# A change to a kernel

A Trainium2 kernel in raw Bass. Each change is traced through the code before it is run; then its result is given, and at the end why.

## The inputs

The reference program's inputs, by name, type and shape:

~~~text
x: float32 [4, 1024, 512]
ctx_1024: float32 [4, 1024, 512]
L0_xattn_Wq: float32 [512, 512]
L0_xattn_Wk: float32 [512, 512]
L0_xattn_Wv: float32 [512, 512]
L0_xattn_bv: float32 [512]
L0_xattn_Wo: float32 [512, 512]
L0_xattn_bo: float32 [512]
L0_ffn_controller: float32 [512, 32, 4]
L0_ffn_f1: float32 [512, 32, 4, 32]
L0_ffn_bias: float32 [32, 4, 32]
L0_ffn_f2: float32 [32, 4, 32, 512]
~~~

## The kernel

This version passes the check below. Parts that the changes do not touch are left out, as marked.

~~~python
from contextlib import ExitStack
import concourse.bass as bass
from concourse import mybir
F32 = mybir.dt.float32
F32R = mybir.dt.float32r
BF16 = mybir.dt.bfloat16
ALU = mybir.AluOpType
ACT = mybir.ActivationFunctionType
AX = mybir.AxisListType
P = 128
B, S, D = 4, 1024, 512
H, HD = 16, 32
HG = 4
NG = H // HG
T = B * S
CH = 512
NCH = T // CH
KD = D // P
TT = CH // P
E, ES = 32, 4
NE = E * ES
F = 32
GT = E
NGR = T // GT
E4 = NE // 4
# ... lines 26 to 31 stand in the diff
    m = Plan()
    m.q_hi = nc.dram_tensor("q_hi", (NG, P, T), F32).ap()
# ... lines 34 to 39 stand in the diff
    m.x2 = nc.dram_tensor("x_mid", (T, D), F32).ap()
    m.xn = nc.dram_tensor("x_mid_norm", (T, D), F32).ap()
# ... lines 42 to 173 stand in the diff
                body(0, True, False)
                with act.Fori(1, NCH - 1) as c:
                    body(c, False, False)
                body(NCH - 1, False, True)
            @block.vector
            def _(dve):
# ... lines 180 to 249 stand in the diff
                with dve.Fori(1, NCH - 1) as c:
                    body(c, False, False)
# ... lines 252 to 303 stand in the diff
    STEPS = [(0, 0), (0, 3), (0, 1), (0, 2)] + [(1, j) for j in (4, 0, 5, 1, 6, 2, 7, 3)]
    NS = len(STEPS)
    SPAN = [(max(CH * sh, P * j), CH * (sh + 1) - max(CH * sh, P * j)) for sh, j in STEPS]
    TOGETHER = [CH // w if w <= CH // 2 else 1 for _, w in SPAN]
    UNITS = [HG // n for n in TOGETHER]
    UNIT0 = [sum(UNITS[:k]) for k in range(NS + 1)]
    DIAG = [k for k, (sh, j) in enumerate(STEPS) if P * j >= CH * sh]
    CHUNKS = [(h, i, 0, (i + 1) * P, True) for h in range(HG) for i in range(ST // 2)]
    EARLY = len(CHUNKS)
    for h in range(HG):
        for i in range(ST // 2, ST):
            CHUNKS.append((h, i, 0, CH, False))
            CHUNKS.append((h, i, CH, (i + 1) * P - CH, True))
    NC = len(CHUNKS)
    TRIED = [sum(c[3] for c in CHUNKS[:n] if c[4]) for n in range(NC + 1)]
    SINGLE = 3
    GROUPS = [[[k] for k in range(NS)] if it < SINGLE else [[k, k + 1] for k in range(0, NS, 2)] for it in range(NIT)]
    LEFT = [21, 12, 5] + [0] * (NIT - 3)
    TURN_LATE = [3, 3, 2] + [0] * (NIT - 3)
    PROLOGUE = NC - LEFT[0]
    SLOTS_P = 4
    MASK0 = {k: sum(UNITS[i] for i in DIAG[:n]) for n, k in enumerate(DIAG)}
    MASKS = sum(UNITS[k] for k in DIAG)
    FULL = [k for k, (sh, j) in enumerate(STEPS) if P * j < CH * sh]
# ... lines 328 to 332 left out
    TURN_SLOT = 2
# ... lines 334 to 340 left out
    def plan():
        length = [3.44 * SPAN[k][1] / CH + 0.4 + 4 * max(0.12, SPAN[(k + 1) % NS][1] / 2400) for k in range(NS)]
        takes, turn_early = [], []
        for it in range(NIT):
            long = [sum(length[k] for k in group) if it < SINGLE else 1.0 for group in GROUPS[it]]
            last, stop = len(long) - 1, TURN_LATE[it]
# ... lines 347 to 353 left out
            room = [sum(long[stop:i + 1]) / sum(long[stop:]) for i in range(len(long))]
# ... lines 355 to 364 left out
    TAKES, TURN_EARLY = plan()
    BEFORE, total = {}, PROLOGUE
    for it in range(NIT):
        for g in range(len(GROUPS[it])):
            BEFORE[it, g] = total
            total += TAKES[it][g]
    RINGS = {}
    with ExitStack() as ctx:
        def sb(name, shape, dt):
# ... lines 374 to 388 stand in the diff
        mx_l = sb("mx_l", [P, HG * ST // 2], F32)
        m_row = [sb(f"m_row{i}", [HG * ST // 2, P], F32R) for i in range(2)]
        o_sb = sb("o_sb", [P, 2, CH], F32)
        d_sb = sb("d_sb", [P, 2, CH], F32)
        d_t = sb("d_t", [P, 2, NB, 32], F32)
        r_t = sb("r_t", [P, 2, NB], F32)
        r_sb = sb("r_sb", [P, 2, CH], F32)
        o_n = sb("o_n", [P, 2, CH], F32)
# ... lines 397 to 408 stand in the diff
        joined = sem("joined")
        step_done = sem("step_done")
        values_done = sem("values_done")
        mx_filled = sem("mx_filled")
        mx_read = sem("mx_read")
# ... lines 414 to 420 left out
        spread = sem("spread")
# ... lines 422 to 435 left out
        for it in range(NIT):
            for g in range(len(GROUPS[it])):
                first = sum(portions(TAKES[it][g], 2 * HG)[:TURN_SLOT])
                if it < SINGLE and g == TURN_LATE[it]:
                    place("turn", 2 * it + 1)
                if g == TURN_EARLY[it]:
                    place("turn", 2 * it + 2)
                for n in range(TAKES[it][g]):
                    if n == first and it >= SINGLE and g == TURN_LATE[it]:
                        place("turn", 2 * it + 1)
# ... lines 446 to 481 stand in the diff
                                 o_n[:, half]).then_inc(o_stored[half], 16)
                def place_row(turn):
                    it, late = turn // 2, turn % 2
                    sp.wait_ge(m_row_ready, turn + 1)
                    sp.dma_start(qs[it % SLOTS][R:R + 1, late].rearrange("p h s -> p (h s)").bitcast(F32),
                                 m_row[late][:].bitcast(F32)).then_inc(m_placed, 16)
                place_row(0)
                load(sp, 1)
                for it in range(NIT):
                    place_row(2 * it + 1)
                    if it > 0:
                        store(it - 1, 1)
                    if it >= SINGLE and it + 1 < NIT:
# ... lines 495 to 500 stand in the diff
                    store(it, 0)
                store(NIT - 1, 1)
                for half in range(2):
                    sp.wait_ge(o_stored[half], 16 * NIT)
            @block.gpsimd
            def _(pool):
                for i in range(SLOTS):
                    pool.memset(ks[i][R:R + 1].bitcast(F32), 1.0).then_inc(row_ready, 1)
                pool.wait_ge(row_ready, SLOTS)
                pool.wait_ge(const_in, 48)
                def mask(it, k):
                    e0, m = ident[:, 0:1], TOGETHER[k]
                    for u in range(UNITS[k]):
                        pool.wait_ge(exp_done, it * UNIT0[NS] + UNIT0[k] + u + 1)
                        if STEPS[k][1] == 0:
                            pool.tensor_tensor(pt[:, k % SLOTS_P, u, 0:1], e0, e0, ALU.mult)
                            part = pt[:, k % SLOTS_P, u, 1:P]
                            pool.affine_select(part, part, [[1, P - 1]], ALU.is_ge, 0.0, base=0,
                                               channel_multiplier=-1).then_inc(masked, 1)
                        else:
                            part = pt[:, k % SLOTS_P, u * m:(u + 1) * m, 0:P]
                            pool.affine_select(part, part, [[0, m], [1, P]], ALU.is_ge, 0.0, base=-1,
                                               channel_multiplier=-1).then_inc(masked, 1)
                def join(it, n):
                    if n == 1 and it > 0:
                        pool.wait_ge(step_done, it * NS)
                    for h in range(HG):
                        pool.wait_ge(exp_done, it * UNIT0[NS] + UNIT0[FULL[n]] + h + 1)
                        if n > 1:
                            pool.wait_ge(joined, (it * JOINS + n - 2) * HG + h + 1)
                        first = pt[:, FULL[0] % SLOTS_P, h] if n == 1 else p_sum[:, h]
                        pool.tensor_tensor(p_sum[:, h], first, pt[:, FULL[n] % SLOTS_P, h], ALU.add).then_inc(joined, 1)
                def divide(it, half):
                    pool.wait_ge(spread, it * 2 + half + 1)
                    pool.wait_ge(o_read, (it * 2 + half) * 2 + 2)
                    if it > 0:
                        pool.wait_ge(o_stored[half], it * 16)
                    pool.tensor_tensor(o_n[:, half], o_sb[:, half], r_sb[:, half], ALU.mult).then_inc(divided, 1)
                for it in range(NIT):
                    for k in DIAG:
                        mask(it, k)
                        if k in (4, 8):
                            half = 1 if k == 4 else 0
# ... lines 544 to 549 left out
            def _(dve):
                dve.memset(ones[:], 1.0).then_inc(const_ready, 1)
                dve.memset(ban[:, 0:CH - P], 0.0).then_inc(const_ready, 1)
                dve.wait_ge(const_in, 48)
                dve.wait_ge(const_ready, 2)
                def invert(it, half):
                    n = it * 2 + half
                    dve.wait_ge(o_read, n * 2 + 2)
                    dve.transpose(d_t[:, half].rearrange("p b c -> p (b c)"), d_sb[:, half]).then_inc(d_turned, 1)
                    dve.wait_ge(d_turned, n + 1)
                    dve.reciprocal(r_t[:, half], d_t[:, half, :, 0]).then_inc(inverted, 1)
# ... lines 561 to 563 left out
                    dve.transpose(r_sb[:, half], r_t[:, half].unsqueeze(2).broadcast_to([P, NB, 32])
                                  ).then_inc(spread, 1)
                def maximum(n):
# ... lines 567 to 576 left out
                    if diag:
                        dve.tensor_tensor_reduce(tried[:, TRIED[c]:TRIED[c] + w], got, ban0[:] if i == 0 else ban[:, CH - w:CH],
                                                 1.0, -3e38, ALU.add, ALU.max, to[:, col:col + 1]).then_inc(mx_read, 1)
# ... lines 580 to 588 left out
                for it in range(NIT):
                    for g in range(len(GROUPS[it])):
                        if g in inversions(it):
                            half = inversions(it)[g]
# ... lines 593 to 598 left out
            def _(act):
                def negate(turn):
                    it, late = turn // 2, turn % 2
# ... lines 602 to 747 left out
def route(nc, a, m, keep):
    NT = T // P
    GQ = P // GT
    CHAIN = 7
    XR = 3
    MID, END = 2, 3
    with ExitStack() as ctx:
        def sb(name, shape, dt):
            return ctx.enter_context(nc.sbuf_tensor(name, shape, dt))
        def sem(name):
            return ctx.enter_context(nc.semaphore(name))
# ... lines 759 to 763 left out
        ident = sb("ident3", [P, P], F32)
# ... lines 765 to 770 left out
        xn = sb("xn3", [P, XR, D], F32)
        xn_t = sb("xn_t", [P, 2, KD, P], F32)
        stats = sb("stats3", [P, 6], F32)
        mv = sb("mv3", [P, 2], F32)
        ve = sb("ve3", [P, 1], F32)
        half = sb("half_ve3", [P, 1], F32)
        sd = sb("sd3", [P, 1], F32)
        r0 = sb("r03", [P, 1], F32)
        r1 = sb("r13", [P, 1], F32)
        rstd = sb("rstd3", [P, 1], F32)
        best = sb("best", [P, GQ], F32)
        pick_t = sb("pick_t", [P, XR, P], F32)
        bank = ctx.enter_context(nc.psum_tensor("p3_bank", [P, 8, 512], F32))
        A, TB, LB, DB = 0, 2, 4, 6
        const_in = sem("c3_in")
# ... lines 786 to 796 left out
        chain = sem("chain3")
        sd_done = sem("sd3_done")
        xn_done = sem("xn3_done")
        turned = sem("turned")
# ... lines 801 to 924 left out
                def link(i, n, ins):
                    ins.then_inc(chain, 1)
                    dve.wait_ge(chain, i * CHAIN + n)
# ... lines 928 to 959 left out
                def moments(i):
                    dve.wait_ge(chain, i * CHAIN + 1)
                    dve.bn_aggr(mv[:], stats[:]).then_inc(chain, 1)
# ... lines 963 to 1034 left out
def experts(nc, a, m, kept):
    NT = T // P
    GQ = P // GT
    TS = 4
    SETS = NT // TS
    EQ = 4
    NQ = E4 // EQ
    UT = 4
    XR, SR = 3, 4
    HALVES = 2
    DH = D // HALVES
    UNITS = B * HALVES
    CHUNKS = DH // P
# ... lines 1048 to 1051 left out
    RING = 3
    ONCE = 32
    SUM = 2 * RING
    SUMS = [(h * CHUNKS + ch, b * 2 + w) for b in range(B) for h in range(HALVES) for ch in range(CHUNKS) for w in range(2)]
    with ExitStack() as ctx:
        def sb(name, shape, dt):
            return ctx.enter_context(nc.sbuf_tensor(name, shape, dt))
        def sem(name):
            return ctx.enter_context(nc.semaphore(name))
# ... lines 1061 to 1065 left out
        bank = ctx.enter_context(nc.psum_tensor("p4_bank", [P, 8, 512], F32))
# ... lines 1067 to 1075 left out
        hi_done = sem("xd_hi_done")
        lo_done = sem("xd_lo_done")
# ... lines 1078 to 1084 left out
        x_in = [sem(f"x4_in{i}") for i in range(XR)]
# ... lines 1086 to 1089 left out
        turned = sem("y_turned")
# ... lines 1091 to 1099 left out
        with nc.Block() as block:
# ... lines 1101 to 1167 left out
            def _(act):
# ... lines 1169 to 1176 left out
                def activate(n):
                    act.wait_ge(inner_done, (KD - 1) * NQ + n + 1)
                    part = inner[:, n * EQ:(n + 1) * EQ]
# ... lines 1180 to 1215 left out
            def _(dve):
                def add_up(k, n):
                    part = inner[:, n * EQ:(n + 1) * EQ]
                    got = bank[:, n].rearrange("p (e g) -> p e g", e=EQ)
                    dve.wait_ge(hidden, k * NQ + n + 1)
                    if k == 0:
                        dve.tensor_tensor(part, got, bias[:, n * EQ:(n + 1) * EQ].unsqueeze(2).broadcast_to([P, EQ, NGR]),
                                          ALU.add).then_inc(inner_done, 1)
                    else:
                        dve.wait_ge(inner_done, (k - 1) * NQ + n + 1)
                        dve.tensor_tensor(part, got, part, ALU.add).then_inc(inner_done, 1)
                def turn(u, ch):
# ... lines 1228 to 1233 left out
                    ins.then_inc(turned, 1)
# ... lines 1235 to 1246 left out
            def _(pe):
                def gather(k, n):
                    if k > 0:
                        pe.wait_ge(lo_done, (k - 1) * SETS + n + 1)
# ... lines 1251 to 1255 left out
                    for t in range(TS):
                        i = n * TS + t
                        for x in (x_hi, x_lo):
                            for g in range(GQ):
                                part = slice(g * GT, (g + 1) * GT)
                                mm = pe.matmul(bank[:, n % 2 * GQ + g, t * NE:(t + 1) * NE], x[part, i], pick_tok[part, i],
                                               start=x is x_hi, stop=x is x_lo, tile_position=(g * GT, 0))
                    mm.then_inc(gathered, 1)
                def layer_one(k):
# ... lines 1265 to 1268 left out
                    for n in range(NQ):
                        for e in range(EQ):
                            for q in range(4):
                                es = e * IDX + n // 2 * 8 + q // 2 * 4 + n % 2 * 2 + q % 2
                                mm = pe.matmul(bank[q * F:(q + 1) * F, n, e * NGR:(e + 1) * NGR],
                                               f1[:, k % 2, es * F:(es + 1) * F], disp[:, es], start=True, stop=True,
                                               tile_position=(0, q * F), skip_group_check=True)
                        mm.then_inc(hidden, 1)
                def make(u, pair):
# ... lines 1278 to 1284 left out
                    else:
                        pe.wait_ge(inner_done, (KD - 1) * NQ + n * 2 + 2)
                    for i in range(2):
                        for q in range(qp * 2, qp * 2 + 2):
                            part = slice(q * F, (q + 1) * F)
                            for c in range(4):
                                e = (mp * 2 + i) * 4 + c
                                mm = pe.matmul(bank[c * GT:(c + 1) * GT, n % RING * 2 + q % 2, i * DH:(i + 1) * DH],
                                               inner[part, e, b * GT:(b + 1) * GT], f2[e // PIECE][part, e % PIECE, h * DH:(h + 1) * DH],
                                               start=True, stop=True, tile_position=(q * F, c * GT), skip_group_check=True)
                    mm.then_inc(made, 1)
                def combine(u, ch):
                    for w in range(2):
                        v = (u * CHUNKS + ch) * 2 + w
                        if v == 0:
                            pe.wait_ge(pick_in, 16 * 4)
                            pe.wait_ge(inner_done, KD * NQ)
                        if w == 0:
                            pe.wait_ge(turned, u * CHUNKS + ch + 1)
                        if v >= 2:
                            pe.wait_ge(sum_kept, v - 1)
                        for n in range(UT):
                            i = SUMS[v][1] * UT + n
                            for g in range(GQ):
                                mm = pe.matmul(bank[g * GT:(g + 1) * GT, SUM + v % 2, n * P:(n + 1) * P],
                                               pick[:, i, g * GT:(g + 1) * GT], y_rows[ch][:, ((w * UT + n) * GQ + g) // 2, :, g % 2],
                                               start=True, stop=True, tile_position=(0, g * GT))
                        mm.then_inc(summed, 1)
# ... lines 1313 to 1318 left out
                for u in range(UNITS):
                    for pair in range(PAIRS):
                        if u + 1 < UNITS:
                            make(u + 1, pair)
                        if pair == 1 and u > 0:
                            combine(u - 1, 1)
                        if pair == 4:
# ... lines 1326 to 1333 stand in the diff
        keep = Plan()
        keep.inner = sb("inner", [P, E4, NGR], F32)
        keep.pick_at = nc.sbuf_base
        keep.pick_tok = sb("pick_tok", [P, T // P, NE], F32R)
        keep.x_hi_at = nc.sbuf_base
        keep.x_hi = sb("x_hi", [P, T // P, P], F32R)
        keep.x_lo_at = nc.sbuf_base
        keep.x_lo = sb("x_lo", [P, T // P, P], F32R)
        keep.f1_at = nc.sbuf_base
# ... lines 1343 to 1345 left out
        keep.raw_in = ctx.enter_context(nc.semaphore("xn_raw_in"))
        route(nc, a, m, keep)
        experts(nc, a, m, keep)
def layout(**inputs):
    import numpy as np
    def arr(x):
        return np.ascontiguousarray(np.asarray(x))
    i = inputs
    ctx = arr(i["ctx_1024"])
    r = np.arange(P)
    ban = np.where(r[:, None] >= r[None, :], np.float32(MASKED), np.float32(0))
    ban0 = ban.copy()
    ban0[0, 0] = 0.0
# ... lines 1359 to 1364 stand in the diff
        "wo_t": arr(arr(i["L0_xattn_Wo"]).T),
        "bv": arr(i["L0_xattn_bv"]),
        "bo": arr(i["L0_xattn_bo"]),
        "controller": arr(i["L0_ffn_controller"]).reshape(D, NE),
        "f1": arr(i["L0_ffn_f1"]).reshape(D, NE * F),
        "bias_col": arr(arr(i["L0_ffn_bias"]).reshape(4, 4, 2, 2, 2, F).transpose(2, 4, 5, 1, 3, 0)).reshape(P, E4),
        "f2": arr(arr(i["L0_ffn_f2"]).reshape(4, 4, 2, 2, 2, F, D).transpose(2, 4, 5, 1, 3, 0, 6)).reshape(P, E4, D),
        "ident": np.eye(P, dtype=np.float32),
        "mask_st": arr(np.stack([ban.T, ban0.T])),
# ... lines 1374 to 1389 left out
~~~

## The check

Each version is built for the chip and then run in the instruction-level simulator with its race detector on. The run must end, and the outputs must be finite and agree with the reference within bounds. A version can fail by a data race, a semaphore race, a deadlock, NaN or inf, wrong values, a read of memory that it has not written, or a refusal by the build. The simulator fills memory that was never written with NaN and refuses most reads of bytes that still belong to an earlier tile. The race detector takes semaphore waits and drains, with what follows from them, as order. Queue order serves between TensorE's matmuls and transposes, except in the row-tile case below; on another engine it does not order a compute instruction's write after an earlier compute instruction's read, whatever the distance. It also counts as data races, when nothing orders them, two engines on one PSUM bank and 32-partition quadrant, reads included; two matmuls from different row tiles of one tiling mode into one bank and quadrant; and two Pool instructions in which different Q7 cores both read or both write the same 16 partitions, the cores being counted from each operand's start partition. A wait on an engine's compute instruction covers its earlier compute instructions. Most reads of SBUF or PSUM bytes last written under another tensor's name are refused, padding included.

## Change 1, to the kernel above

~~~diff
--- before.py
+++ after.py
@@ -26,6 +26,7 @@
 EPS = 1e-5
 SCALE = float(HD) ** -0.5
 MASKED = -1e30
+SLOTS = 3
 class Plan:
     pass
 def scratch(nc):
@@ -34,6 +35,7 @@
     m.q_lo = nc.dram_tensor("q_lo", (NG, P, T), F32).ap()
     m.k_hi = nc.dram_tensor("k_hi", (NG, P, T), F32).ap()
     m.k_lo = nc.dram_tensor("k_lo", (NG, P, T), F32).ap()
+    m.mean_rstd = nc.dram_tensor("mean_rstd_rows", (NCH, 2, CH), F32).ap()
     m.v = nc.dram_tensor("v_rows", (T, D), F32).ap()
     m.o = nc.dram_tensor("o_t", (NG, P, T), F32).ap()
     m.pick = nc.dram_tensor("pick_rows", (T // P, NE, P), F32).ap()
@@ -42,132 +44,214 @@
     return m
 def held(eng, value):
     return value if isinstance(value, int) else eng.snap(value)
-def project(nc, a, m):
+def room(nc, ctx):
+    def sb(name, shape, dt):
+        return ctx.enter_context(nc.sbuf_tensor(name, shape, dt))
+    def sem(name):
+        return ctx.enter_context(nc.semaphore(name))
+    r = Plan()
+    r.ks_at = -(-nc.sbuf_base // 64) * 64
+    r.ks = [sb(f"k_stack{i}", [P, HG, S], F32R) for i in range(SLOTS)]
+    r.qs_at = nc.sbuf_base
+    r.qs = [sb(f"q_stack{i}", [P, 2, HG, CH], F32R) for i in range(SLOTS)]
+    r.vt_at = nc.sbuf_base
+    r.vt = [sb(f"v_tile{i}", [P, S // P, P], F32) for i in range(SLOTS)]
+    r.pt = sb("p_t", [P, 4, HG, CH], F32)
+    r.p_sum = sb("p_sum", [P, HG, CH], F32)
+    r.ban_at = nc.sbuf_base
+    r.ban = sb("ban", [P, CH], F32)
+    r.ban0 = sb("ban0", [P, P], F32)
+    r.tried_at = nc.sbuf_base
+    r.tried = sb("tried", [P, HG * 2 * CH // P * (CH // P + 1) // 2 * P], BF16)
+    r.ident = sb("ident2", [P, P], F32)
+    r.rest_at = nc.sbuf_base
+    r.q_stored = sem("q_stored")
+    r.const_in = sem("const_in")
+    r.first_in = sem("first_in")
+    r.rest_in = sem("rest_in")
+    r.loaded = [sem(f"loaded{i}") for i in range(SLOTS)]
+    return r
+def fetch_q(eng, m, r, it, half, done):
+    b, g, slot = it // NG, it % NG, it % SLOTS
+    for n, part in enumerate((m.q_hi, m.q_hi, m.q_lo)):
+        src = part.rearrange("g (h p) (b s) -> b g p h s", p=HD, b=B)[b, g, :, :, half * CH:(half + 1) * CH]
+        eng.dma_start(r.qs[slot][n * HD:(n + 1) * HD, half].bitcast(F32), src).then_inc(done, 16)
+def fetch_k(eng, m, r, it, cols, done):
+    b, g, slot = it // NG, it % NG, it % SLOTS
+    for n, part in enumerate((m.k_hi, m.k_lo, m.k_hi)):
+        src = part.rearrange("g (h p) (b s) -> b g p h s", p=HD, b=B)[b, g, :, :, cols]
+        eng.dma_start(r.ks[slot][n * HD:(n + 1) * HD, :, cols].bitcast(F32), src).then_inc(done, 16)
+def fetch_v(eng, m, r, it):
+    src = m.v.rearrange("(b t p) (g n) -> b g p t n", b=B, p=P, g=NG)[it // NG, it % NG]
+    eng.dma_start(r.vt[it % SLOTS][:], src).then_inc(r.loaded[it % SLOTS], 16)
+def project(nc, a, m, r):
     with ExitStack() as ctx:
-        def sb(name, shape, dt):
-            return ctx.enter_context(nc.sbuf_tensor(name, shape, dt))
+        def at(name, shape, dt, offset):
+            return nc.alloc_sbuf_tensor_at(name, shape, dt, offset=offset)
         def sem(name):
             return ctx.enter_context(nc.semaphore(name))
-        w_raw = sb("w_raw", [P, 3, KD, D], F32)
-        w_hi = sb("w_hi", [P, 3, KD, D], F32R)
-        w_lo = sb("w_lo", [P, 3, KD, D], F32R)
-        bv_row = sb("bv_row", [P, D], F32)
-        ident = sb("ident", [P, P], F32)
-        x_in = sb("x_in", [P, TT, D], F32)
-        xn = sb("xn", [P, TT, D], F32)
-        c_in = sb("c_in", [P, KD, CH], F32)
-        c_hi = sb("c_hi", [P, KD, CH], F32R)
-        c_lo = sb("c_lo", [P, KD, CH], F32R)
-        t_hi = sb("t_hi", [P, KD, CH], F32R)
-        t_lo = sb("t_lo", [P, KD, CH], F32R)
-        k_hi = sb("k_hi_s", [P, NG, CH], F32R)
-        k_lo = sb("k_lo_s", [P, NG, CH], F32R)
-        q_hi = sb("q_hi_s", [P, NG, CH], F32R)
-        q_lo = sb("q_lo_s", [P, NG, CH], F32R)
-        v_out = sb("v_out", [P, TT, D], F32)
-        stats = sb("stats", [P, TT, 6], F32)
-        mv = sb("mv", [P, TT, 2], F32)
-        ve = sb("ve", [P, TT], F32)
-        sd = sb("sd", [P, TT], F32)
-        r0 = sb("r0", [P, TT], F32)
-        r1 = sb("r1", [P, TT], F32)
-        r2 = sb("r2", [P, TT], F32)
-        rstd = sb("rstd", [P, TT], F32)
-        gate = sb("gate", [P, 1], F32)
+        TILE = KD * CH * 4
+        w_raw = at("w_raw", [P, 3, KD, D], F32, r.ks_at)
+        w_hi = at("w_hi", [P, 3, KD, D], F32R, r.qs_at - 3 * TILE)
+        x_in = at("x_in", [P, TT, D], F32, r.qs_at)
+        c_in = at("c_in", [P, KD, CH], F32, r.qs_at + TILE)
+        x_t = at("x_t", [P, KD, CH], F32, r.qs_at + 2 * TILE)
+        bv_row = at("bv_row", [P, D], F32, r.qs_at + 3 * TILE)
+        q_hi = at("q_hi_s", [P, NG, CH], F32R, r.qs_at + 4 * TILE)
+        q_lo = at("q_lo_s", [P, NG, CH], F32R, r.qs_at + 5 * TILE)
+        spread = at("mean_rstd", [P, 2, CH], F32, r.vt_at)
+        late = r.vt_at + 2 * CH * 4
+        t_hi = at("t_hi", [P, KD, CH], F32R, late)
+        t_lo = at("t_lo", [P, KD, CH], F32R, late + TILE)
+        c_hi = at("c_hi", [P, KD, CH], F32R, late + 2 * TILE)
+        c_lo = at("c_lo", [P, KD, CH], F32R, late + 3 * TILE)
+        k_hi = at("k_hi_s", [P, NG, CH], F32R, late + 4 * TILE)
+        k_lo = at("k_lo_s", [P, NG, CH], F32R, late + 5 * TILE)
+        v_out = at("v_out", [P, TT, D], F32, r.tried_at)
+        small = r.tried_at + TILE
+        stats = at("stats", [P, TT, 6], F32, small)
+        mv = at("mv", [P, TT, 2], F32, small + 128)
+        ve = at("ve", [P, TT], F32, small + 192)
+        sd = at("sd", [P, TT], F32, small + 224)
+        r0 = at("r0", [P, TT], F32, small + 256)
+        r1 = at("r1", [P, TT], F32, small + 288)
+        r2 = at("r2", [P, TT], F32, small + 320)
+        gate = at("gate", [P, 1], F32, small + 352)
+        w_lo = at("w_lo", [P, 3, KD, D], F32R, r.rest_at)
         bank = ctx.enter_context(nc.psum_tensor("p1_bank", [P, 8, 512], F32))
-        W_ORDER = (1, 2, 0)
-        consts_in = sem("consts_in")
-        w_in = [sem(f"w_in{i}") for i in range(3)]
+        piece_in = [sem(f"piece_in{k}") for k in range(KD)]
+        piece_hi = sem("piece_hi")
+        piece_lo = sem("piece_lo")
+        bv_in = sem("bv_in")
+        w_in = [sem("wq_in"), None, sem("wv_in")]
         w_hi_done = sem("w_hi_done")
         w_lo_done = sem("w_lo_done")
         x_loaded = sem("x_loaded")
+        x_t_loaded = sem("x_t_loaded")
         c_loaded = sem("c_loaded")
         c_hi_done = sem("c_hi_done")
         c_lo_done = sem("c_lo_done")
         chain = sem("chain")
         sd_ready = sem("sd_ready")
-        xn_ready = sem("xn_ready")
+        spread_out = sem("spread_out")
+        spread_in = sem("spread_in")
+        less_mean = sem("less_mean")
+        x_t_ready = sem("x_t_ready")
+        t_hi_done = sem("t_hi_done")
+        t_lo_done = sem("t_lo_done")
         filled = sem("filled")
         hi_done = sem("hi_done")
         lo_done = sem("lo_done")
         k_stored = sem("k_stored")
-        q_stored = sem("q_stored")
         v_stored = sem("v_stored")
+        q_stored = r.q_stored
         xr = a.x.rearrange("b s d -> (b s) d").rearrange("(c t p) d -> c p t d", t=TT, p=P)
+        xt = a.x_t.rearrange("c (k p) s -> c p k s", p=P)
         cr = a.ctx_t.rearrange("c (k p) s -> c p k s", p=P)
+        wr = [w.rearrange("(k p) n -> p k n", p=P) for w in (a.wq_t, a.wk_t, a.wv_t)]
         vr = m.v.rearrange("(c t p) d -> c p t d", t=TT, p=P)
+        row_out = m.mean_rstd.rearrange("c n (t p) -> c p t n", p=P)
         by_chunk = {n: x.rearrange("g p (c s) -> c p g s", c=NCH) for n, x in
                     (("k_hi", m.k_hi), ("k_lo", m.k_lo), ("q_hi", m.q_hi), ("q_lo", m.q_lo))}
-        GPC = 16
-        APC = 12
+        GPC = 12
+        APC = 8
         CHAIN = 8
+        HALVES = [slice(0, KD // 2), slice(KD // 2, KD)]
         with nc.Block() as block:
             @block.sync
             def _(sp):
+                def mean_rstd(c, c_plus):
+                    sp.wait_ge(chain, held(sp, c * CHAIN + CHAIN))
+                    sp.dma_start(row_out[c], mv[:]).then_inc(spread_out, 16)
+                    sp.wait_ge(spread_out, held(sp, c_plus * 16))
+                    sp.dma_start(spread[:], m.mean_rstd[c].unsqueeze(0).broadcast_to([P, 2, CH])).then_inc(spread_in, 16)
+                for k in range(KD):
+                    sp.dma_start(c_in[:, k], cr[0][:, k]).then_inc(piece_in[k], 16)
+                    sp.dma_start(w_raw[:, 1, k], wr[1][:, k]).then_inc(piece_in[k], 16)
                 sp.dma_start(x_in[:], xr[0]).then_inc(x_loaded, 16)
-                sp.dma_start(ident[:], a.ident).then_inc(consts_in, 16)
-                sp.dma_start(bv_row[:], a.bv.unsqueeze(0).broadcast_to([P, D])).then_inc(consts_in, 16)
-                sp.dma_start(c_in[:], cr[0]).then_inc(c_loaded, 16)
-                for i in W_ORDER:
-                    w = (a.wq_t, a.wk_t, a.wv_t)[i]
-                    sp.dma_start(w_raw[:, i], w.rearrange("(k p) n -> p k n", p=P)).then_inc(w_in[i], 16)
-                def body(c, last):
-                    cur, nxt = held(sp, c), held(sp, c + 1)
-                    x_free, k_done = held(sp, c * TT + TT), held(sp, c * GPC + 8)
-                    v_done, q_done = held(sp, c * GPC + 12), held(sp, c * GPC + 16)
+                sp.dma_start(w_raw[:, 2], wr[2]).then_inc(w_in[2], 16)
+                sp.dma_start(bv_row[:], a.bv.unsqueeze(0).broadcast_to([P, D])).then_inc(bv_in, 16)
+                sp.dma_start(w_raw[:, 0], wr[0]).then_inc(w_in[0], 16)
+                sp.dma_start(x_t[:], xt[0]).then_inc(x_t_loaded, 16)
+                mean_rstd(0, 1)
+                def body(c, first, last):
+                    cur, nxt, after = held(sp, c), held(sp, c + 1), held(sp, c + 2)
                     if not last:
-                        sp.wait_ge(xn_ready, x_free)
+                        sp.wait_ge(chain, held(sp, c * CHAIN + 1))
                         sp.dma_start(x_in[:], xr[nxt]).then_inc(x_loaded, 16)
-                        sp.wait_ge(c_lo_done, nxt)
+                        if first:
+                            sp.wait_ge(piece_lo, 2 * KD)
+                        else:
+                            sp.wait_ge(c_lo_done, cur)
                         sp.dma_start(c_in[:], cr[nxt]).then_inc(c_loaded, 16)
-                    sp.wait_ge(lo_done, k_done)
+                    sp.wait_ge(lo_done, held(sp, c * GPC + 4))
                     sp.dma_start(by_chunk["k_hi"][cur], k_hi[:].bitcast(F32)).then_inc(k_stored, 16)
                     sp.dma_start(by_chunk["k_lo"][cur], k_lo[:].bitcast(F32)).then_inc(k_stored, 16)
-                    sp.wait_ge(lo_done, v_done)
+                    if last:
+                        first_round()
+                    else:
+                        sp.wait_ge(t_lo_done, held(sp, c * 2 + 2))
+                        sp.dma_start(x_t[:], xt[nxt]).then_inc(x_t_loaded, 16)
+                        mean_rstd(nxt, after)
+                    sp.wait_ge(lo_done, held(sp, c * GPC + 8))
                     sp.dma_start(vr[cur], v_out[:]).then_inc(v_stored, 16)
-                    sp.wait_ge(lo_done, q_done)
+                    sp.wait_ge(lo_done, held(sp, c * GPC + 12))
                     sp.dma_start(by_chunk["q_hi"][cur], q_hi[:].bitcast(F32)).then_inc(q_stored, 16)
                     sp.dma_start(by_chunk["q_lo"][cur], q_lo[:].bitcast(F32)).then_inc(q_stored, 16)
-                with sp.Fori(0, NCH - 1) as c:
-                    body(c, False)
-                body(NCH - 1, True)
+                def first_round():
+                    sp.wait_ge(q_stored, 32 * (NCH - 1))
+                    sp.wait_ge(k_stored, 32 * (NCH - 1))
+                    sp.wait_ge(v_stored, 16 * (NCH - 1))
+                    sp.wait_ge(w_lo_done, 2)
+                    sp.wait_ge(piece_lo, 2 * KD)
+                    sp.wait_ge(chain, (NCH - 1) * CHAIN + 1)
+                    sp.wait_ge(c_lo_done, NCH - 1)
+                    sp.wait_ge(x_t_ready, 2 * NCH)
+                    fetch_q(sp, m, r, 0, 0, r.first_in)
+                    fetch_k(sp, m, r, 0, slice(0, CH), r.first_in)
+                    sp.dma_start(r.ban[:, CH - P:CH], a.mask_st[0]).then_inc(r.const_in, 16)
+                    sp.dma_start(r.ban0[:], a.mask_st[1]).then_inc(r.const_in, 16)
+                    sp.dma_start(r.ident[:], a.ident).then_inc(r.const_in, 16)
+                    fetch_q(sp, m, r, 0, 1, r.rest_in)
+                    fetch_k(sp, m, r, 0, slice(CH, S), r.rest_in)
+                    fetch_v(sp, m, r, 0)
+                body(0, True, False)
+                with sp.Fori(1, NCH - 1) as c:
+                    body(c, False, False)
+                body(NCH - 1, False, True)
                 sp.wait_ge(k_stored, 32 * NCH)
                 sp.wait_ge(v_stored, 16 * NCH)
-                sp.wait_ge(q_stored, 32 * NCH)
             @block.scalar
             def _(act):
-                def weight_hi(n):
-                    i = W_ORDER[n]
+                def weight_hi(i):
                     act.wait_ge(w_in[i], 16)
                     act.copy(w_hi[:, i], w_raw[:, i]).then_inc(w_hi_done, 1)
-                def next_chunk_sd(c):
+                def chunk_sd(c):
                     act.wait_ge(chain, c * CHAIN + 3)
                     act.activation(sd[:], ve[:], ACT.Sqrt).then_inc(sd_ready, 1)
-                def next_chunk_hi(c, first):
-                    act.wait_ge(c_loaded, 16 * c + 16)
-                    if not first:
-                        act.wait_ge(filled, (c - 1) * GPC + 12)
-                    act.copy(c_hi[:], c_in[:]).then_inc(c_hi_done, 1)
-                next_chunk_sd(0)
-                next_chunk_hi(0, True)
+                for k in range(KD):
+                    act.wait_ge(piece_in[k], 32)
+                    act.copy(c_hi[:, k], c_in[:, k]).then_inc(piece_hi, 1)
+                    act.copy(w_hi[:, 1, k], w_raw[:, 1, k]).then_inc(piece_hi, 1)
+                chunk_sd(0)
+                weight_hi(2)
                 weight_hi(0)
                 def body(c, first, last):
-                    for k in range(KD):
-                        act.wait_ge(filled, c * GPC + k + 1)
-                        act.copy(t_hi[:, k], bank[:, k]).then_inc(hi_done, 1)
-                    if first:
-                        weight_hi(1)
-                        weight_hi(2)
                     for g in range(NG):
-                        act.wait_ge(filled, c * GPC + 4 + g + 1)
+                        act.wait_ge(filled, c * GPC + g + 1)
                         if not first and g == 0:
                             act.wait_ge(k_stored, 32 * c)
                         act.copy(k_hi[:, g], bank[:, 4 + g]).then_inc(hi_done, 1)
+                    for n, half in enumerate(HALVES):
+                        act.wait_ge(x_t_ready, c * 2 + n + 1)
+                        act.copy(t_hi[:, half], x_t[:, half]).then_inc(t_hi_done, 1)
                     if not last:
-                        next_chunk_sd(c + 1)
-                        next_chunk_hi(c + 1, False)
+                        chunk_sd(c + 1)
+                        act.wait_ge(c_loaded, 16 * c + 16)
+                        act.wait_ge(filled, c * GPC + 8)
+                        act.copy(c_hi[:], c_in[:]).then_inc(c_hi_done, 1)
                     for g in range(NG):
-                        act.wait_ge(filled, c * GPC + 12 + g + 1)
+                        act.wait_ge(filled, c * GPC + 8 + g + 1)
                         if not first and g == 0:
                             act.wait_ge(q_stored, 32 * c)
                         act.copy(q_hi[:, g], bank[:, 4 + g]).then_inc(hi_done, 1)
@@ -180,70 +264,79 @@
                 def link(c, n, ins):
                     ins.then_inc(chain, 1)
                     dve.wait_ge(chain, c * CHAIN + n)
-                def ln_rstd(c, n):
-                    dve.wait_ge(sd_ready, c + 1)
-                    link(c, n, dve.reciprocal(r0[:], sd[:]))
-                    link(c, n + 1, dve.tensor_tensor(r1[:], r0[:], r0[:], ALU.mult))
-                    link(c, n + 2, dve.tensor_tensor(r2[:], r1[:], ve[:], ALU.mult))
-                    link(c, n + 3, dve.tensor_scalar(r1[:], r2[:], -0.5, 1.5, ALU.mult, ALU.add))
-                    link(c, n + 4, dve.tensor_tensor(rstd[:], r0[:], r1[:], ALU.mult))
-                def ln_apply(c, t, first):
-                    if not first and t == 0:
-                        dve.wait_ge(filled, (c - 1) * GPC + 4)
-                    dve.tensor_scalar(xn[:, t], x_in[:, t], mv[:, t, 0:1], rstd[:, t:t + 1],
-                                      ALU.subtract, ALU.mult).then_inc(xn_ready, 1)
-                def ctx_lo(c, first):
-                    dve.wait_ge(c_hi_done, c + 1)
-                    dve.tensor_tensor(c_lo[:], c_in[:], c_hi[:].bitcast(F32), ALU.subtract).then_inc(c_lo_done, 1)
-                def stats_all(c):
+                def moments(c, first):
                     dve.wait_ge(x_loaded, 16 * c + 16)
                     for t in range(TT):
                         ins = dve.bn_stats(stats[:, t], x_in[:, t])
                     link(c, 1, ins)
                     dve.memset(gate[:], 0.0)
+                    if not first:
+                        dve.wait_ge(spread_out, 16 * c)
                     for t in range(TT):
                         ins = dve.bn_aggr(mv[:, t], stats[:, t])
                     link(c, 2, ins)
                     link(c, 3, dve.tensor_scalar(ve[:], mv[:, :, 1], EPS, None, ALU.add))
-                stats_all(0)
-                ln_rstd(0, 4)
-                for t in range(TT):
-                    ln_apply(0, t, True)
-                ctx_lo(0, True)
-                def weight_lo(n):
-                    i = W_ORDER[n]
+                def rstd(c):
+                    dve.wait_ge(sd_ready, c + 1)
+                    link(c, 4, dve.reciprocal(r0[:], sd[:]))
+                    link(c, 5, dve.tensor_tensor(r1[:], r0[:], r0[:], ALU.mult))
+                    link(c, 6, dve.tensor_tensor(r2[:], r1[:], ve[:], ALU.mult))
+                    link(c, 7, dve.tensor_scalar(r1[:], r2[:], -0.5, 1.5, ALU.mult, ALU.add))
+                    dve.tensor_tensor(mv[:, :, 1], r0[:], r1[:], ALU.mult).then_inc(chain, 1)
+                def normalise(c):
+                    dve.wait_ge(x_t_loaded, 16 * c + 16)
+                    dve.wait_ge(spread_in, 16 * c + 16)
+                    for half in HALVES:
+                        dve.tensor_tensor(x_t[:, half], x_t[:, half],
+                                          spread[:, 0].unsqueeze(1).broadcast_to([P, KD // 2, CH]),
+                                          ALU.subtract).then_inc(less_mean, 1)
+                    for n, half in enumerate(HALVES):
+                        dve.wait_ge(less_mean, c * 2 + n + 1)
+                        dve.tensor_tensor(x_t[:, half], x_t[:, half],
+                                          spread[:, 1].unsqueeze(1).broadcast_to([P, KD // 2, CH]),
+                                          ALU.mult).then_inc(x_t_ready, 1)
+                def weight_lo(n, i):
                     dve.wait_ge(w_hi_done, n + 1)
                     dve.tensor_tensor(w_lo[:, i], w_raw[:, i], w_hi[:, i].bitcast(F32),
                                       ALU.subtract).then_inc(w_lo_done, 1)
-                weight_lo(0)
+                for k in range(KD):
+                    dve.wait_ge(piece_hi, 2 * k + 1)
+                    dve.tensor_tensor(c_lo[:, k], c_in[:, k], c_hi[:, k].bitcast(F32),
+                                      ALU.subtract).then_inc(piece_lo, 1)
+                    dve.wait_ge(piece_hi, 2 * k + 2)
+                    dve.tensor_tensor(w_lo[:, 1, k], w_raw[:, 1, k], w_hi[:, 1, k].bitcast(F32),
+                                      ALU.subtract).then_inc(piece_lo, 1)
+                moments(0, True)
+                rstd(0)
+                weight_lo(0, 2)
+                weight_lo(1, 0)
                 def body(c, first, last):
-                    for k in range(KD):
-                        dve.wait_ge(hi_done, c * APC + k + 1)
-                        dve.tensor_tensor(t_lo[:, k], bank[:, k], t_hi[:, k].bitcast(F32),
-                                          ALU.subtract).then_inc(lo_done, 1)
-                    if first:
-                        dve.wait_ge(consts_in, 32)
-                        weight_lo(1)
-                        weight_lo(2)
                     for g in range(NG):
-                        dve.wait_ge(hi_done, c * APC + 4 + g + 1)
+                        if g == 2:
+                            normalise(c)
+                        dve.wait_ge(hi_done, c * APC + g + 1)
                         dve.tensor_tensor(k_lo[:, g], bank[:, 4 + g], k_hi[:, g].bitcast(F32),
                                           ALU.subtract).then_inc(lo_done, 1)
-                    if not last:
-                        stats_all(c + 1)
+                    for n, half in enumerate(HALVES):
+                        dve.wait_ge(t_hi_done, c * 2 + n + 1)
+                        dve.tensor_tensor(t_lo[:, half], x_t[:, half], t_hi[:, half].bitcast(F32),
+                                          ALU.subtract).then_inc(t_lo_done, 1)
+                    if first:
+                        dve.wait_ge(bv_in, 16)
                     for t in range(TT):
-                        dve.wait_ge(filled, c * GPC + 8 + t + 1)
+                        dve.wait_ge(filled, c * GPC + 4 + t + 1)
                         if not first and t == 0:
                             dve.wait_ge(v_stored, 16 * c)
                         dve.tensor_tensor(v_out[:, t], bank[:, t], bv_row[:], ALU.add).then_inc(lo_done, 1)
                         if not last and t == 0:
-                            ln_rstd(c + 1, 4)
-                        if not last:
-                            ln_apply(c + 1, t, False)
+                            moments(c + 1, False)
+                        if not last and t == 1:
+                            rstd(c + 1)
                     if not last:
-                        ctx_lo(c + 1, False)
+                        dve.wait_ge(c_hi_done, c + 1)
+                        dve.tensor_tensor(c_lo[:], c_in[:], c_hi[:].bitcast(F32), ALU.subtract).then_inc(c_lo_done, 1)
                     for g in range(NG):
-                        dve.wait_ge(hi_done, c * APC + 8 + g + 1)
+                        dve.wait_ge(hi_done, c * APC + 4 + g + 1)
                         dve.tensor_tensor(q_lo[:, g], bank[:, 4 + g], q_hi[:, g].bitcast(F32),
                                           ALU.subtract).then_inc(lo_done, 1)
                 body(0, True, False)
@@ -252,52 +345,50 @@
                 body(NCH - 1, False, True)
             @block.tensor
             def _(pe):
-                pe.wait_ge(consts_in, 32)
-                def split_product(out, lhs, rhs):
-                    for k in range(KD):
+                def split_product(out, lhs, rhs, ks):
+                    for k in ks:
                         (lh, ll), (rh, rl) = lhs(k), rhs(k)
                         pe.matmul(out, lh, rh, start=(k == 0), stop=False)
                         pe.matmul(out, lh, rl, start=False, stop=False)
                         mm = pe.matmul(out, ll, rh, start=False, stop=(k == KD - 1))
-                    mm.then_inc(filled, 1)
+                    if ks[-1] == KD - 1:
+                        mm.then_inc(filled, 1)
+                def keys(g, ks):
+                    split_product(bank[:, 4 + g],
+                                  lambda k: [w[:, 1, k, g * P:(g + 1) * P] for w in (w_hi, w_lo)],
+                                  lambda k: [c_hi[:, k], c_lo[:, k]], ks)
                 def body(c, first):
-                    pe.wait_ge(xn_ready, c * TT + TT)
-                    for k in range(KD):
+                    if first:
+                        for k in range(KD):
+                            pe.wait_ge(piece_lo, 2 * k + 2)
+                            for g in range(NG):
+                                keys(g, [k])
+                        pe.wait_ge(w_lo_done, 1)
+                    else:
+                        pe.wait_ge(c_lo_done, c)
+                        for g in range(NG):
+                            pe.wait_ge(lo_done, (c - 1) * GPC + 8 + g + 1)
+                            keys(g, range(KD))
+                    for t in range(TT):
                         if not first:
-                            pe.wait_ge(lo_done, (c - 1) * GPC + 8 + k + 1)
-                        for t in range(TT):
-                            mm = pe.transpose(bank[:, k, t * P:(t + 1) * P], xn[:, t, k * P:(k + 1) * P], ident[:])
-                        mm.then_inc(filled, 1)
-                    pe.wait_ge(c_lo_done, c + 1)
-                    if first:
-                        pe.wait_ge(w_lo_done, 1)
-                    for g in range(NG):
-                        if not first:
-                            pe.wait_ge(lo_done, (c - 1) * GPC + 12 + g + 1)
-                        split_product(bank[:, 4 + g],
-                                      lambda k: [w[:, 1, k, g * P:(g + 1) * P] for w in (w_hi, w_lo)],
-                                      lambda k: [c_hi[:, k], c_lo[:, k]])
+                            pe.wait_ge(lo_done, (c - 1) * GPC + 4 + t + 1)
+                        split_product(bank[:, t],
+                                      lambda k: [x[:, k, t * P:(t + 1) * P] for x in (c_hi, c_lo)],
+                                      lambda k: [w_hi[:, 2, k], w_lo[:, 2, k]], range(KD))
                     if first:
                         pe.wait_ge(w_lo_done, 2)
-                    for t in range(TT):
-                        pe.wait_ge(lo_done, c * GPC + t + 1)
-                        split_product(bank[:, t],
-                                      lambda k: [x[:, k, t * P:(t + 1) * P] for x in (c_hi, c_lo)],
-                                      lambda k: [w_hi[:, 2, k], w_lo[:, 2, k]])
-                    if first:
-                        pe.wait_ge(w_lo_done, 3)
+                    pe.wait_ge(t_lo_done, c * 2 + 2)
                     for g in range(NG):
-                        pe.wait_ge(lo_done, c * GPC + 4 + g + 1)
+                        pe.wait_ge(lo_done, c * GPC + g + 1)
                         split_product(bank[:, 4 + g],
                                       lambda k: [w[:, 0, k, g * P:(g + 1) * P] for w in (w_hi, w_lo)],
-                                      lambda k: [t_hi[:, k], t_lo[:, k]])
+                                      lambda k: [t_hi[:, k], t_lo[:, k]], range(KD))
                 body(0, True)
                 with pe.Fori(1, NCH) as c:
                     body(c, False)
-def attend(nc, a, m):
+def attend(nc, a, m, r):
     NIT = B * NG
     ST = S // P
-    SLOTS = 3
     R = 3 * HD
     NB = CH // 32
     LOADS = 10 * 16
@@ -374,15 +465,7 @@
             return ctx.enter_context(nc.sbuf_tensor(name, shape, dt))
         def sem(name):
             return ctx.enter_context(nc.semaphore(name))
-        ks = [sb(f"k_stack{i}", [P, HG, S], F32R) for i in range(SLOTS)]
-        qs = [sb(f"q_stack{i}", [P, 2, HG, CH], F32R) for i in range(SLOTS)]
-        vt = [sb(f"v_tile{i}", [P, ST, P], F32) for i in range(SLOTS)]
-        pt = sb("p_t", [P, SLOTS_P, HG, CH], F32)
-        p_sum = sb("p_sum", [P, HG, CH], F32)
-        ban = sb("ban", [P, CH], F32)
-        ban0 = sb("ban0", [P, P], F32)
-        tried = sb("tried", [P, TRIED[NC]], BF16)
-        ident = sb("ident2", [P, P], F32)
+        ks, qs, vt, pt, p_sum, ban, ban0, tried, ident = r.ks, r.qs, r.vt, r.pt, r.p_sum, r.ban, r.ban0, r.tried, r.ident
         ones = sb("ones", [P, HD], F32)
         mx_e = sb("mx_e", [P, HG * ST // 2], F32)
         mx_ab = sb("mx_ab", [P, 2, HG * ST // 2], F32)
@@ -397,12 +480,9 @@
         bank = ctx.enter_context(nc.psum_tensor("p2_bank", [P, 8, 512], F32))
         SR, MR = 3, 3
         SB, MX, OB, DB = 0, 3, 6, 7
-        const_in = sem("const_in")
+        const_in, first_in, rest_in, loaded = r.const_in, r.first_in, r.rest_in, r.loaded
         const_ready = sem("const_ready")
         row_ready = sem("row_ready")
-        first_in = sem("first_in")
-        rest_in = sem("rest_in")
-        loaded = [sem(f"loaded{i}") for i in range(SLOTS)]
         scored = sem("scored")
         exp_done = sem("exp_done")
         masked = sem("masked")
@@ -446,36 +526,15 @@
                     place("chunk", BEFORE[it, g] + n)
                 if TAKES[it][g] <= first and it >= SINGLE and g == TURN_LATE[it]:
                     place("turn", 2 * it + 1)
-        def load_q(eng, it, half, done):
-            b, g, slot = it // NG, it % NG, it % SLOTS
-            for r, part in enumerate((m.q_hi, m.q_hi, m.q_lo)):
-                src = part.rearrange("g (h p) (b s) -> b g p h s", p=HD, b=B)[b, g, :, :, half * CH:(half + 1) * CH]
-                eng.dma_start(qs[slot][r * HD:(r + 1) * HD, half].bitcast(F32), src).then_inc(done, 16)
-        def load_k(eng, it, cols, done):
-            b, g, slot = it // NG, it % NG, it % SLOTS
-            for r, part in enumerate((m.k_hi, m.k_lo, m.k_hi)):
-                src = part.rearrange("g (h p) (b s) -> b g p h s", p=HD, b=B)[b, g, :, :, cols]
-                eng.dma_start(ks[slot][r * HD:(r + 1) * HD, :, cols].bitcast(F32), src).then_inc(done, 16)
-        def load_v(eng, it):
-            src = m.v.rearrange("(b t p) (g n) -> b g p t n", b=B, p=P, g=NG)[it // NG, it % NG]
-            eng.dma_start(vt[it % SLOTS][:], src).then_inc(loaded[it % SLOTS], 16)
         def load(eng, it):
             done = loaded[it % SLOTS]
-            load_q(eng, it, 0, done)
-            load_k(eng, it, slice(0, S), done)
-            load_q(eng, it, 1, done)
-            load_v(eng, it)
+            fetch_q(eng, m, r, it, 0, done)
+            fetch_k(eng, m, r, it, slice(0, S), done)
+            fetch_q(eng, m, r, it, 1, done)
+            fetch_v(eng, m, r, it)
         with nc.Block() as block:
             @block.sync
             def _(sp):
-                load_q(sp, 0, 0, first_in)
-                load_k(sp, 0, slice(0, CH), first_in)
-                sp.dma_start(ban[:, CH - P:CH], a.mask_st[0]).then_inc(const_in, 16)
-                sp.dma_start(ban0[:], a.mask_st[1]).then_inc(const_in, 16)
-                sp.dma_start(ident[:], a.ident).then_inc(const_in, 16)
-                load_q(sp, 0, 1, rest_in)
-                load_k(sp, 0, slice(CH, S), rest_in)
-                load_v(sp, 0)
                 def store(it, half):
                     sp.wait_ge(divided, it * 2 + half + 1)
                     sp.dma_start(m.o.rearrange("g p (b s) -> b g p s", b=B)[it // NG, it % NG][:, half * CH:(half + 1) * CH],
@@ -495,6 +554,8 @@
                         place_row(2 * it + 2)
                     if it + 2 < NIT:
                         sp.wait_ge(step_done, it * NS + FETCH)
+                        if it == 0:
+                            sp.wait_ge(r.q_stored, 32 * NCH)
                         load(sp, it + 2)
                     if it < SINGLE:
                         place_row(2 * it + 2)
@@ -1326,8 +1387,10 @@
                             combine(u, 0)
                 combine(UNITS - 1, 1)
 def build(nc, a, m):
-    project(nc, a, m)
-    attend(nc, a, m)
+    with ExitStack() as ctx:
+        shared = room(nc, ctx)
+        project(nc, a, m, shared)
+        attend(nc, a, m, shared)
     with ExitStack() as ctx:
         def sb(name, shape, dt):
             return ctx.enter_context(nc.sbuf_tensor(name, shape, dt))
@@ -1359,6 +1422,7 @@
     out = {
         "x": arr(i["x"]),
         "ctx_t": arr(ctx.reshape(NCH, CH, D).transpose(0, 2, 1)),
+        "x_t": arr(arr(i["x"]).reshape(NCH, CH, D).transpose(0, 2, 1)),
         "wq_t": arr(arr(i["L0_xattn_Wq"]).T),
         "wk_t": arr(arr(i["L0_xattn_Wk"]).T),
         "wv_t": arr(arr(i["L0_xattn_Wv"]).T),
~~~

### Trace

1. Hunks in order.
- `SLOTS` becomes global, and a DRAM tensor `mean_rstd` (8, 2, 512) is new.
- `room` allocates the attention buffers and eight semaphores before `project`. `fetch_q/k/v` replace `load_q/k/v`.
- `project` places its tensors inside those buffers, except `w_lo`, which starts at `r.rest_at` behind them. It replaces PE transposes with a host-transposed `x_t` normalised by `spread`. GPC becomes 12 and APC 8, and new semaphores appear.
- SP gains `mean_rstd` and `first_round`. ACT, DVE and PE are reordered.
- `attend` takes `r`, loses its first loads, and waits on `r.q_stored` before load 2.
- `build` shares the room, and `layout` adds `x_t`.

2. Do the placed tensors overlap each other? TILE = 4·512·4 = 8192.
- `ks` is 3·16384 = 6 TILE. `w_raw` takes 3 TILE from `ks_at`, and `w_hi` takes the other 3 ending at `qs_at`.
- `qs` is 6 TILE: x_in, c_in, x_t, bv_row, q_hi, q_lo.
- From `vt_at`, spread has 4096 bytes and six tiles follow, ending at 53248. `vt`+`pt`+`p_sum` is 12288+32768+8192 = 53248, so `ban` is untouched.
- In `tried` (20480 bytes), v_out and the small tensors end at 8192+356. Stats needs 96 of 128 bytes and mv 32 of 64.
- `TRIED[NC]` is 4·(1280+1280) = 10240. The new expression is 4·2·512//128·5//2·128 = 10240.
- The room sums to 175104 bytes, and `w_lo` ends near 199680, below about 208 KiB. The regions are disjoint.

3. Startup: can keys read unwritten pieces? For each k, SP loads `c_in[:, k]` and `w_raw[:, 1, k]` on `piece_in[k]`, and ACT waits for 32. `piece_hi` goes 1,2,...,8. DVE waits 2k+1 and 2k+2, and PE waits `piece_lo` 2k+2. The four open groups lie in banks 4 to 7, one each, so no `start` clears another group's bits. `filled` rises only at k = 3, giving 4. V waits `w_lo_done` 1 (index 2 is converted first) and Q waits 2.

4. Counts. PE fills K 4, V 4, Q 4 = 12. DVE `lo_done` is 4+4+4 = 12. ACT `hi_done` is 4+4 = 8. At c=1, keys g wait `lo_done` 8+g+1, which is the Q read of bank 4+g. V tile t waits 4+t+1. Q waits 12+g+1, the K read in this chunk. At c=7 the same forms give 72+8+g+1 and 84+g+1. ACT reads a bank before DVE does, through `hi_done`, and PE returns only after `lo_done`. No two engines meet in a bank.

5. Chain. `moments` gives 1, 2, 3, `rstd` gives 4 to 7, and the write into `mv[:, :, 1]` gives 8. The write at step 8 follows the `ve` read through link 3. The next `r0` write is preceded by `chain` 8c+9, which needs the eighth. SP waits `c*CHAIN + CHAIN` of the chunk itself, stores mv, waits `spread_out`, then reads the DRAM rows back. The Trainium skill's page on DMA says the full increment is what orders a dependent DMA, and this wait is the full one. The next `bn_aggr` waits `spread_out` 16(c+1), so mv is not overwritten while being stored.

6. Is `spread` or `x_t` overwritten while read? For c=0, SP waits `t_lo_done` 2 before loading x_t of chunk 1 and calling `mean_rstd(1, 2)`. DVE's t_lo follows both multiplies and ACT's t_hi copies. For c=6 the wait is 14. Each in-place multiply waits its own `less_mean` 2c+n+1. Shapes are [P, 2, 512] on each side, with tokens on the free axis in both `x_t` and `row_out`'s `(t p)`. The values agree with LayerNorm.

7. t_hi and t_lo for chunk c against PE's Q of c-1: ACT has passed `filled` 12c+4, and DVE holds the matching `hi_done`. PE completes in order, so Q of c-1 is over. ACT's t_hi against DVE's earlier read of it is covered by the later `x_t_ready`. c_hi waits `filled` 12c+8, after K and V of the chunk, and c_lo follows `c_hi_done`. c_in is reloaded after `piece_lo` 8 or `c_lo_done` c. These places hold.

8. Deadlock? In chunk c SP waits for chain 8(c+1)+8. DVE reaches it after V tiles 0 and 1. `moments(c+1)` needs x_in, which SP issued at the top of the body. ACT's `chunk_sd(c+1)` comes after t_hi, which needs only `normalise(c)`. That one needs `spread_in` 16(c+1), loaded in SP's previous body or in the prologue. DVE's c_lo needs `c_loaded` 16(c+1), also from the top. V's t=0 needs `v_stored` 16c from the previous body. No cycle.

9. `first_round` at c=7. Could `k_stored` 224 be met by chunk 7's two stores, already issued? ACT waited `k_stored` 32·7 before writing k_hi of chunk 7, and SP issued the stores only after `lo_done` 88, so 224 was already reached. `q_stored` and `v_stored` of chunk 7 are not yet issued. The fetches read tokens 0 to 1023, chunks 0 and 1.

10. What the fetches overwrite: `qs[0]` = x_in and c_in, guarded by `chain` 57 and `c_lo_done` 7. `ks[0]` = first two thirds of w_raw, guarded by `w_lo_done` 2 and `piece_lo` 8, with w_hi outside. `vt[0]` = spread, guarded by `x_t_ready` 16. `ban`, `ban0` and `ident` cover nothing.

11. The removed final wait on `q_stored`: chunk 7 still streams q_hi/q_lo out of `qs[2]` at block end. `load(sp, 1)` touches `qs[1]` (x_t, bv_row), `ks[1]` and `vt[1]`, whose users are engines finished with the block. `load(sp, 2)` is preceded by `sp.wait_ge(r.q_stored, 32 * NCH)`. `place_row` for iterations 0 and 1 goes to slots 0 and 1, and slot 2's comes later on SP. The Pool memset touches only `ks`, partition 96. DRAM reads of chunk 7 begin at iteration 12, after that wait. The project stores of k and v are waited for in full.

12. Carried semaphores are held by the outer `ExitStack`, so the in-flight increments land on live ones: 96 on `first_in`, 96 on `rest_in`, 16 on `loaded[0]`, 48 on `const_in`, the old counts. DVE's `ban[:, 0:CH - P]` memset is disjoint from the DMA. Slot 0's loaded rows are written under their own names before use. The local `room` inside `plan` does not hide the function where `build` calls it. Whether the omitted lines rebind `r`, and how `a.x_t` is declared, is not visible.

13. Legality: DVE `tensor_tensor` operands start at partition 0, and mask and normalise operands stay in SBUF. The store of mv has a strided last dimension, which the Trainium skill's DMA page describes as one descriptor per element: 1024 of them, slow but legal. More `held` values are snapped into registers on SP. The Trainium skill does not say what the limit is.

14. Weighing: no fault was found on the printed lines. The riskiest access is load 2 over q_hi/q_lo, closed by the `r.q_stored` wait, with `first_round` over live project buffers next, closed by its eight waits. The forecast is a pass, with residual doubt over address placement and unseen lines.

Verdict before the run: it passes the check (chance of passing: 83 in 100).

### Result

The version was refused by the build.

~~~text
ValueError: Your last dimension for mean_rstd_rows ap.ap=[[1, 128], [128, 4], [512, 2]] isn't contiguous! This results in O(n) DMAs for 1 element each. Fix or silence with `dma_start(..., allow_slow_non_contiguous=True)` or `with nc.allow_non_contiguous_dma(reason=...)`, which add [1, 1] padding
  line 1392, in build: project(nc, a, m, shared)
  line 161, in project: @block.sync
  line 176, in _: mean_rstd(0, 1)
  line 165, in mean_rstd: sp.dma_start(row_out[c], mv[:]).then_inc(spread_out, 16)
~~~

## Trying a fix

The build refuses the store in `mean_rstd(0, 1)`. `row_out[c]` steps 1 over 128 partitions, 128 over four tiles and 512 over two statistics, so its last dimension is not contiguous. Step 13 saw this pattern but took it as legal. The change set it off by pairing DRAM rows of shape (2, 512) with `mv`, which holds (tile, statistic) per partition.

This repair makes the store contiguous without moving the stride into the readback. Rows of (token, statistic), with token `p * TT + t`, give each partition eight consecutive floats. `x_in` now serves only `bn_stats`, so `xr` can load tokens in that order. `spread` then loads contiguous pairs in token order, and the Vector engine reads each statistic at step 2.

~~~diff
--- before.py
+++ after.py
@@ -36,5 +36,5 @@
     m.k_hi = nc.dram_tensor("k_hi", (NG, P, T), F32).ap()
     m.k_lo = nc.dram_tensor("k_lo", (NG, P, T), F32).ap()
-    m.mean_rstd = nc.dram_tensor("mean_rstd_rows", (NCH, 2, CH), F32).ap()
+    m.mean_rstd = nc.dram_tensor("mean_rstd_rows", (NCH, CH, 2), F32).ap()
     m.v = nc.dram_tensor("v_rows", (T, D), F32).ap()
     m.o = nc.dram_tensor("o_t", (NG, P, T), F32).ap()
@@ -100,5 +100,5 @@
         q_hi = at("q_hi_s", [P, NG, CH], F32R, r.qs_at + 4 * TILE)
         q_lo = at("q_lo_s", [P, NG, CH], F32R, r.qs_at + 5 * TILE)
-        spread = at("mean_rstd", [P, 2, CH], F32, r.vt_at)
+        spread = at("mean_rstd", [P, CH, 2], F32, r.vt_at)
         late = r.vt_at + 2 * CH * 4
         t_hi = at("t_hi", [P, KD, CH], F32R, late)
@@ -146,10 +146,10 @@
         v_stored = sem("v_stored")
         q_stored = r.q_stored
-        xr = a.x.rearrange("b s d -> (b s) d").rearrange("(c t p) d -> c p t d", t=TT, p=P)
+        xr = a.x.rearrange("b s d -> (b s) d").rearrange("(c p t) d -> c p t d", t=TT, p=P)
         xt = a.x_t.rearrange("c (k p) s -> c p k s", p=P)
         cr = a.ctx_t.rearrange("c (k p) s -> c p k s", p=P)
         wr = [w.rearrange("(k p) n -> p k n", p=P) for w in (a.wq_t, a.wk_t, a.wv_t)]
         vr = m.v.rearrange("(c t p) d -> c p t d", t=TT, p=P)
-        row_out = m.mean_rstd.rearrange("c n (t p) -> c p t n", p=P)
+        row_out = m.mean_rstd.rearrange("c (p t) n -> c p t n", p=P)
         by_chunk = {n: x.rearrange("g p (c s) -> c p g s", c=NCH) for n, x in
                     (("k_hi", m.k_hi), ("k_lo", m.k_lo), ("q_hi", m.q_hi), ("q_lo", m.q_lo))}
@@ -165,5 +165,5 @@
                     sp.dma_start(row_out[c], mv[:]).then_inc(spread_out, 16)
                     sp.wait_ge(spread_out, held(sp, c_plus * 16))
-                    sp.dma_start(spread[:], m.mean_rstd[c].unsqueeze(0).broadcast_to([P, 2, CH])).then_inc(spread_in, 16)
+                    sp.dma_start(spread[:], m.mean_rstd[c].unsqueeze(0).broadcast_to([P, CH, 2])).then_inc(spread_in, 16)
                 for k in range(KD):
                     sp.dma_start(c_in[:, k], cr[0][:, k]).then_inc(piece_in[k], 16)
@@ -289,10 +289,10 @@
                     for half in HALVES:
                         dve.tensor_tensor(x_t[:, half], x_t[:, half],
-                                          spread[:, 0].unsqueeze(1).broadcast_to([P, KD // 2, CH]),
+                                          spread[:, :, 0].unsqueeze(1).broadcast_to([P, KD // 2, CH]),
                                           ALU.subtract).then_inc(less_mean, 1)
                     for n, half in enumerate(HALVES):
                         dve.wait_ge(less_mean, c * 2 + n + 1)
                         dve.tensor_tensor(x_t[:, half], x_t[:, half],
-                                          spread[:, 1].unsqueeze(1).broadcast_to([P, KD // 2, CH]),
+                                          spread[:, :, 1].unsqueeze(1).broadcast_to([P, KD // 2, CH]),
                                           ALU.mult).then_inc(x_t_ready, 1)
                 def weight_lo(n, i):
~~~

The store now steps 8, 2 and 1, and the readback ends in contiguous pairs, so the refusal should go. Every count and the 4096 bytes of `spread` stay as they were. Token order agrees between `xr`, `row_out` and `x_t`, while `vr` keeps its own order. The new risk is a wrong token mapping or the step-2 operand. A larger doubt is a second fault behind a build that stopped early in `project`. Chance of passing: 77 in 100.

The patched version passed the check.

The run confirms the cause: the build accepts the store, and the check passes, so the step-2 operand and the token order hold there; the patched version was not run on a chip. The forecast's "second fault" did not show. The patch cures the fault and adds no wait. It gives up unit-step reads of `spread` in `normalise`. A statistic-major `mv` with the new token order is another place to mend, untested.

## Why change 1 failed

The deciding rule is in the message: in raw Bass, as here, the builder refuses a DMA whose last dimension is not contiguous when neither the call nor a `with` block around it carries an override. The page that step 13 cites gives the cost of such a pattern, one descriptor per element, which is not a permission. Before the change the statistics never left SBUF: `ln_apply` took the mean and `rstd` as per-partition scalars, so no such store existed.

On a chip. The build refuses this version, so no program exists and nothing reaches a chip.

The trace in hindsight. Step 13 met the very store and closed it wrongly: "1024 of them, slow but legal". It took the skill page's account of cost as permission, without asking whether the builder accepts such a pattern unmarked. Writing out the steps of `row_out` and seeing that the printed `dma_start` carries no override would have shown the risk. Other DMAs in the changed `project` code, such as those on `xr`, `cr` and `by_chunk`, keep a last dimension of step 1.

Step 5 checked the order of this store and step 6 its token layout, but neither checked the step of its last dimension. Step 1 also miscounts: `room` makes seven semaphores, four single ones and three `loaded`, not eight. The sums 175104 bytes, 10240 columns and `lo_done` 88 hold on recount. The trace named no second fault, and the patched version's run showed none. Step 14 named address placement and unseen lines as the residual doubt and left this store out.

To carry over. When a change adds a DMA whose DRAM side is a rearranged or sliced view, write out the [step, count] pairs. If the last dimension's step is larger than 1 and neither the call nor a block around it carries an override, expect this builder to refuse it in raw Bass, not merely to run it slowly.
